# A change to a kernel

A Trainium2 kernel in raw Bass. Each change is traced through the code before it is run; then its result is given, and at the end why.

## The inputs

From the reference program:

~~~python
kernel_name = 'mk_adaln_attn_ffn_d1_seqx_r8_ba4d8b'
~~~

The reference program's inputs, by name, type and shape:

~~~text
x: float32 [8, 128, 512]
itok_B_0_23: int32 [8]
itok_B_4_50: int32 [8]
L0_cond_W: float32 [512, 512]
L0_cond_b: float32 [512]
L0_cond_lora_As: float32 [32, 512, 16]
L0_cond_lora_Bs: float32 [32, 16, 512]
L0_attn_scales_q: float32 [4, 4096]
L0_attn_scales_k: float32 [4, 1024]
L0_attn_scales_v: float32 [4, 1024]
L0_attn_scales_o: float32 [32, 512]
L0_attn_qw_q: int32 [512, 4096]
L0_attn_qw_k: int32 [512, 1024]
L0_attn_qw_v: int32 [512, 1024]
L0_attn_qw_o: int32 [4096, 512]
L0_cond2_A: float32 [64, 512, 16]
L0_cond2_B: float32 [64, 16, 512]
L0_ffn_gamma: float32 [512]
L0_ffn_beta: float32 [512]
L0_ffn_w1: float32 [512, 512]
L0_ffn_b1: float32 [512]
L0_ffn_w3: float32 [512, 512]
L0_ffn_b3: float32 [512]
~~~

## The kernel

This version passes the check below. Parts that the changes do not touch are left out, as marked.

~~~python
import concourse.bass as bass
from concourse import mybir
from contextlib import ExitStack
import numpy as np
F32 = mybir.dt.float32
F32R = mybir.dt.float32r
BF16 = mybir.dt.bfloat16
F16 = mybir.dt.float16
I32 = mybir.dt.int32
ALU = mybir.AluOpType
ACT = mybir.ActivationFunctionType
AX = mybir.AxisListType
P = 128
B = 8
D = 512
T = B * P
C = D // P
NH, NKV = 32, 8
REP = NH // NKV
R = 16
HALF = T // 2
HB = B // 2
ZERO = 8.0
SCALE = float(1.0 / np.sqrt(np.float32(P)))
MASKED = -3.0e38
MAGIC = 12582912.0
HALF_ZERO = 1536.0
# ... lines 28 to 33 stand in the diff
def shape_constants():
    t = np.zeros((P, K_END), np.float32)
    t[:, K_ID:K_ID + P] = np.eye(P, dtype=np.float32)
    inv = (np.float32(1.0) / np.power(np.float32(10000.0), np.arange(0, P, 2, dtype=np.float32) / np.float32(P)))
    ang = (np.arange(P, dtype=np.float32)[None, :] * inv.astype(np.float32)[:, None]).astype(np.float32)
    t[:, K_COS:K_COS + P] = np.concatenate([np.cos(ang), np.cos(ang)], 0)
    t[:, K_SIN:K_SIN + P] = np.concatenate([-np.sin(ang), np.sin(ang)], 0)
    t[:, K_TRI:K_TRI + P] = np.where(np.arange(P)[:, None] >= np.arange(P)[None, :], 0.0, MASKED)
    t[:, K_ONE:K_ONE + P] = 1.0
    t[:, K_BLK:K_BLK + B] = np.arange(P)[:, None] // R == np.arange(B)[None, :]
    t[:, K_MAG] = HALF_MAGIC
    t[:, K_PAR:K_PAR + 2] = np.arange(P)[:, None] // R % 2 == np.arange(2)[None, :]
    return t
def build(nc, x, ids_a, ids_b, W, bias, lora_a, lora_b, sc_q, sc_k, sc_v, sc_o, qw_q, qw_k, qw_v, qw_o,
# ... lines 48 to 50 left out
    with ctx:
        ctx.enter_context(nc.allow_non_contiguous_dma(reason="a bias of 512 values, one per partition"))
        def sb(name, shape, dt=F32):
            return ctx.enter_context(nc.sbuf_tensor(name, shape, dt))
        def sem(name):
            return ctx.enter_context(nc.semaphore(name))
        consts = sb("consts", [P, K_END])
        ident, ones = consts[:, K_ID:K_ID + P], consts[:, K_ONE:K_ONE + P]
        tri = consts[:, K_TRI:K_TRI + P]
        cos, sin = consts[:, K_COS:K_COS + P], consts[:, K_SIN:K_SIN + P]
        low_mask = consts[:, K_BLK:K_BLK + B]
        magic = consts[:, K_MAG:K_MAG + 1]
        parity = consts[:, K_PAR:K_PAR + 2]
        ident_b = sb("ident_b", [P, P], BF16)
        ident_h = sb("ident_h", [P, P], F16)
# ... lines 66 to 79 stand in the diff
        kT = sb("kT", [P, T])
        qT = sb("qT", [P, 2, T])
        v_now = sb("v_now", [P, B, P])
        raw_q = sb("raw_q", [P, 2, HALF])
        raw_k = sb("raw_k", [P, 2, HALF])
        raw_v = sb("raw_v", [P, 2, HALF])
        swap_q = sb("swap_q", [P, 2, HALF])
        swap_k = sb("swap_k", [P, 2, HALF])
        rope_c = sb("rope_c", [P, 2, HALF])
        rope_s = sb("rope_s", [P, 2, HALF])
        probs = sb("probs", [P, 2, 2, HALF])
        probsT = sb("probsT", [P, 2, HALF])
        so_cols = sb("so_cols", [P, NH, C])
        so_now = sb("so_now", [P, 2, C])
        sc_cols = sb("sc_cols", [P, NH + 2 * NKV, C])
        sc_now = sb("sc_now", [P, 4, C])
        negmax = sb("negmax", [P, 2, HB])
# ... lines 97 to 102 stand in the diff
        ff_row = sb("ff_row", [P, 2, D])
        rows = sb("rows", [P, 3, D])
        w_q = sb("w_q", [P, 4, D], BF16)
        y_qT = sb("y_qT", [P, 2, 2, C, P], BF16)
        WT = sb("WT", [P, C, D])
        low_bT = sb("low_bT", [P, C, P])
        low_aT = sb("low_aT", [P, D])
        low_gT = sb("low_gT", [P, D])
        low_sum = sb("low_sum", [P, 2])
        squares = sb("squares", [P, HB])
        b3_col = sb("b3_col", [P, C])
        v_flat = v_now[:, :, :].rearrange("p b n -> p (b n)")
        eight = [stage[:, b, :] for b in range(4)] + [raw_v[:, 0, :], raw_v[:, 1, :], v_flat[:, 0:D], v_flat[:, D:2 * D]]
        x_nat = eight
        W_nat = [raw_q[:, 0, :], raw_q[:, 1, :], raw_k[:, 0, :], raw_k[:, 1, :]]
        lA = qT[:, 0, 0:C * P].rearrange("p (c n) -> p c n", c=C)
        lB = qT[:, 0, C * P:C * P + D]
        nA = qT[:, 1, 0:C * P].rearrange("p (c n) -> p c n", c=C)
        nB = qT[:, 1, C * P:C * P + D]
        uT = raw_v[:, 0, 0:2 * P]
# ... lines 123 to 129 left out
        q_flat = qT[:, :, :].rearrange("p a (b i) -> p (a b) i", i=D)
        y_ln = eight
        resid = [q_flat[:, b, :] for b in range(4)] + [WT[:, b, :] for b in range(4)]
        y_tmp, y_h, y_g = (raw_q, raw_k), rope_c, rope_s
        y_out = [t[:, f, :] for t in (probsT, swap_q, swap_k, probs[:, 1, :, :]) for f in range(2)]
        ids = sb("ids", [1, 2, B], I32)
        stats = sb("stats", [P, B, 6])
        moments = sb("moments", [P, B, 2])
        var = sb("var", [P, B])
        std = sb("std", [P, B])
        rstd = sb("rstd", [P, 3, B])
        y_max = sb("y_max", [P, 2, B])
        y_scale = sb("y_scale", [P, 2, B])
        y_inv = sb("y_inv", [P, 2, B])
        pair = [ctx.enter_context(nc.psum_tensor(f"pair{n}", [P, 2, HALF], F32)) for n in range(3)]
        flow = [ctx.enter_context(nc.psum_tensor(f"flow{n}", [P, HALF], F32)) for n in range(2)]
        banks = [pair[n // 2][:, n % 2, :] for n in range(6)] + [flow[0][:, :], flow[1][:, :]]
        d_const, d_la, d_na, d_bias = sem("d_const"), sem("d_la"), sem("d_na"), sem("d_bias")
        d_w = [sem(f"d_w{n}") for n in range(C)]
        d_x = [sem(f"d_x{b}") for b in range(B)]
        d_tables = sem("d_tables")
        d_ids = sem("d_ids")
        d_sc, d_rows = sem("d_sc"), sem("d_rows")
        d_ff = [sem(f"d_ff{k}") for k in range(2 * C)]
        d_wk, d_wv, d_wq, d_wo = sem("d_wk"), sem("d_wv"), sem("d_wq"), [sem("d_wo0"), sem("d_wo1")]
        d_out = [sem("d_out0"), sem("d_out1")]
        consts_made, dve_own = sem("consts_made"), sem("dve_own")
        xT_done, xT_act, xT_dve = sem("xT_done"), sem("xT_act"), sem("xT_dve")
# ... lines 158 to 164 stand in the diff
        lowT_done, lowT_kept = sem("lowT_done"), sem("lowT_kept")
        early_proj, early_first, early_added = sem("early_proj"), sem("early_first"), sem("early_added")
        early_swap_q, early_swap_k = sem("early_swap_q"), sem("early_swap_k")
        early_cos, early_sin, early_scales = sem("early_cos"), sem("early_sin"), sem("early_scales")
        step_done, act_drained, dve_drained = sem("step_done"), sem("act_drained"), sem("dve_drained")
        swapped_q, swapped_k = sem("swapped_q"), sem("swapped_k")
        q_cos, q_sin, q_roped = sem("q_cos"), sem("q_sin"), sem("q_roped")
        k_cos, k_sin, k_roped = sem("k_cos"), sem("k_sin"), sem("k_roped")
        wk_made, wv_made, wq_made, wo_made = sem("wk_made"), sem("wv_made"), sem("wq_made"), sem("wo_made")
        q_scale_set, k_scale_set, v_scale_set = sem("q_scale_set"), sem("k_scale_set"), sem("v_scale_set")
        vT_done, v_kept = sem("vT_done"), sem("v_kept")
# ... lines 176 to 197 left out
        Q, K, V, O = "q", "k", "v", "o"
# ... lines 199 to 247 left out
        STRIP = 2 * R
        STRIPS = [slice(STRIP * q, STRIP * q + STRIP) for q in range(HB)]
        def lora_place(b):
            a = STRIP * (b % HB) + R * (b // HB)
            return slice(a, a + R)
# ... lines 253 to 256 left out
        RESID = [banks[3], banks[7]] + [banks[4]] * (B - 2)
        LATE_OUT = 4
        def turned_rows(m, b):
            return banks[3 if m and b < B - 1 else 1][:, 0:C * P // 2].bitcast(F16)
        def layer_bank(m, b):
            return banks[((5, 5), (6, 7))[m][b % 2]]
        def rounded_rows(m, b):
            return y_tmp[m][:, b % 2, :].bitcast(F16).rearrange("p (n h) -> p n h", h=2)[:, :, 0]
# ... lines 265 to 277 left out
        half = [slice(0, HALF), slice(HALF, T)]
        def linear_bank(k):
            return banks[k]
        def early_bank(u, j):
            return banks[(j % 2, j, (j + 2) % 4)[(u == 2, u < 2, u == 3).index(True)]]
        def raw(kind):
            return {K: raw_k, V: raw_v}.get(kind, raw_q)
        def early_home(kind, f):
            return raw_v[:, 1, :] if kind == Q and f else raw(kind)[:, f, :]
        def flat(ap):
            return ap.rearrange("p f n -> p (f n)")
# ... lines 289 to 298 left out
        def _(sp):
            for m, chosen in enumerate((ids_a, ids_b)):
                sp.dma_start(ids[0:1, m, :], chosen.unsqueeze(0)).then_inc(d_ids, 16)
            for c in range(C):
                sp.dma_start(W_nat[c], W[seq(c), :]).then_inc(d_w[c], 16)
            sp.wait_ge(d_ids, 32)
            for b in range(B):
                ia = sp.value_load(ids[0:1, 0, b:b + 1], min_val=0, max_val=lora_a.shape[0] - 1)
                sp.dma_start(lA[:, :, lora_place(b)],
                             lora_a[bass.ds(ia, 1), :, :].rearrange("a (c p) r -> p (a c) r", p=P)).then_inc(d_la, 16)
                sp.dma_start(lB[lora_place(b), :],
                             lora_b[bass.ds(ia, 1), :, :].rearrange("a r o -> (a r) o")).then_inc(d_la, 16)
            def load_kv(g):
                wait(sp, wk_made, g)
                wait(sp, wv_made, g)
                for j, (w, landed) in enumerate(((qw_k, d_wk), (qw_v, d_wv))):
                    sp.dma_start(wkv_i[:, j, :, :], w[:, bass.ds(g * P, P)].rearrange("(c p) n -> p c n", p=P)).then_inc(landed, 16)
# ... lines 316 to 324 left out
            for b in range(B):
                ib = sp.value_load(ids[0:1, 1, b:b + 1], min_val=0, max_val=low_a.shape[0] - 1)
                sp.dma_start(nA[:, :, b * R:(b + 1) * R],
                             low_a[bass.ds(ib, 1), :, :].rearrange("a (c p) r -> p (a c) r", p=P)).then_inc(d_na, 16)
                sp.dma_start(nB[b * R:(b + 1) * R, :],
# ... lines 330 to 332 left out
            def swap_half(kind, u, f, *before):
                into, done = (swap_k, early_swap_k) if kind == K else (swap_q, early_swap_q)
# ... lines 335 to 337 left out
                for a, b in ((0, P // 2), (P // 2, 0)):
                    sp.dma_start(into[a:a + P // 2, f, :], early_home(kind, f)[b:b + P // 2, :]).then_inc(done, 16)
            def swap(into, source, done):
                for a, b in ((0, P // 2), (P // 2, 0)):
                    sp.dma_start(into[a:a + P // 2, :, :], source[b:b + P // 2, :, :]).then_inc(done, 16)
# ... lines 343 to 352 left out
            swap(swap_q, raw_q, swapped_q)
            def body(g, first, last, loads=True):
                for h in range(REP):
# ... lines 356 to 360 left out
                    if present(h, (Q, 3), first, last):
                        sp.wait_ge(dve_drained, drains_by(g, h, (Q, 3), first, last))
                        wait(sp, q_sin, 2 * n + 2)
                        swap(swap_q, raw_q, swapped_q)
                    if h == 1 and not last:
# ... lines 366 to 369 left out
                        swap(swap_k, raw_k, swapped_k)
# ... lines 371 to 375 left out
            for b in range(B):
# ... lines 377 to 381 left out
            for s in d_out:
                sp.wait_ge(s, 16 * (B // 2))
        @block.gpsimd
        def _(pool):
            pool.wait_ge(d_x[1], 16)
            for b in range(HB, B):
                pool.dma_start(x_nat[b], x[b, :, :]).then_inc(d_x[b], 16)
            pool.dma_start(sc_nat[:, 0:P], sc_q.rearrange("g (h n) -> (g h) n", n=P)).then_inc(d_sc, 16)
            for j, s in enumerate((sc_k, sc_v)):
                pool.dma_start(sc_nat[0:C * NKV, (1 + j) * P:(2 + j) * P],
                             s.rearrange("g (h n) -> (g h) n", n=P)).then_inc(d_sc, 16)
            pool.dma_start(so_nat, sc_o).then_inc(d_sc, 16)
# ... lines 394 to 400 stand in the diff
            pool.tensor_copy(so_now[:, 0:1, :], so_cols[:, 0:1, :]).then_inc(so_set, 1)
            def early_part(table, source, into, f, done):
                pool.tensor_tensor(per_seq(into[:, f, :]), per_seq(source), on_each_seq(table), ALU.mult).then_inc(done, 1)
            def early_add(count, f, target, parts, done):
                pool.wait_ge(early_cos, count)
                pool.wait_ge(early_sin, count)
                pool.tensor_tensor(target[:, half[f]], parts[0][:, f, :], parts[1][:, f, :], ALU.add).then_inc(done, 1)
            pool.wait_ge(early_added, 3)
            pool.wait_ge(ffq_made, 4)
            early_part(cos, raw_k[:, 0, :], k_turned, 0, early_cos)
            pool.wait_ge(early_swap_k, 32)
# ... lines 412 to 418 left out
            early_add(2, 0, qT[:, 0, :], (rope_c, rope_s), q_roped)
            pool.wait_ge(early_added, 9)
            early_part(cos, raw_k[:, 1, :], k_turned, 1, early_cos)
# ... lines 422 to 428 left out
            early_add(4, 1, qT[:, 0, :], (rope_c, rope_s), q_roped)
            copy_scale(0, 2, q_scale_set)
            def body(g, first, last):
                for h in range(REP):
                    n = REP * g + h
                    ahead = not (last and h == 3)
                    def q_part(table, source, into, ready, done, f):
                        pool.wait_ge(*ready)
                        wait(pool, q_roped, 2 * n + f + 1)
                        pool.tensor_tensor(per_seq(into[:, f, :]), per_seq(source[:, f, :]), on_each_seq(table), ALU.mult).then_inc(done, 1)
                    def q_cosine(f):
                        ready = (early_added, 15) if first and h == 0 else (dve_drained, drains_by(g, h - 1, (Q, 3), first, last))
                        q_part(cos, raw_q, rope_c, ready, q_cos, f)
                    def q_sine(f):
                        q_part(sin, swap_q, rope_s, (swapped_q, 32 * n + 32), q_sin, f)
                    def q_add(f):
                        pool.wait_ge(q_cos, 2 * n + f + 1)
                        pool.wait_ge(q_sin, 2 * n + f + 1)
                        pool.tensor_tensor(qT[:, (h + 1) % 2, half[f]], rope_c[:, f, :], rope_s[:, f, :], ALU.add).then_inc(q_roped, 1)
                    def k_cosine(f):
                        pool.wait_ge(swapped_k, 32 * g + 32)
                        pool.tensor_tensor(per_seq(raw_k[:, f, :]), per_seq(raw_k[:, f, :]), on_each_seq(cos), ALU.mult).then_inc(k_cos, 1)
                    def k_sine(f):
                        pool.wait_ge(swapped_k, 32 * g + 32)
                        pool.tensor_tensor(per_seq(swap_k[:, f, :]), per_seq(swap_k[:, f, :]), on_each_seq(sin), ALU.mult).then_inc(k_sin, 1)
                    def k_add(f):
# ... lines 455 to 457 left out
                        pool.tensor_tensor(kT[:, half[f]], raw_k[:, f, :], swap_k[:, f, :], ALU.add).then_inc(k_roped, 1)
                    def normalise(f):
                        pool.wait_ge(inv_done, 2 * n + f + 1)
                        pr = per_seq(probs[:, 0, f, :])
                        pool.tensor_tensor(pr, pr, rowinv[:, f, :].unsqueeze(2).broadcast_to([P, HB, P]), ALU.mult).then_inc(probs_done, 1)
# ... lines 463 to 500 left out
            pool.tensor_tensor(low_gT[:, :], low_aT[:, :], rows[:, 0, :], ALU.mult).then_inc(low_scaled, 1)
            pool.tensor_copy(ident_h[:, :], ident).then_inc(half_made, 1)
            def add_bias(b):
                pool.wait_ge(ff_scaled[0], b + 1)
                pool.tensor_tensor(y_h[:, b % 2, :], y_h[:, b % 2, :], rows[:, 2, :], ALU.add).then_inc(b1_added, 1)
            def add_residual(b):
                pool.wait_ge(ff_scaled[1], b + 1)
                pool.wait_ge(res_kept, b + 1)
                pool.tensor_tensor(y_out[b], probs[:, 0, b % 2, :], resid[b], ALU.add).then_inc(out_made, 1)
# ... lines 510 to 522 left out
        def _(act):
            act.dma_start(consts[:, 0:P], const_dram[:, 0:P]).then_inc(d_const, 16)
            for b in range(HB):
                act.dma_start(x_nat[b], x[b, :, :]).then_inc(d_x[b], 16)
# ... lines 527 to 530 left out
            act.activation(std[:, 0:1], ident[:, 0:1], ACT.Exp).then_inc(table_set, 1)
            def keep_x(b, bank):
                act.wait_ge(xT_done, b + 1)
                act.activation(accT[:, :, seq(b)], bank.rearrange("p (c n) -> p c n", c=C), ACT.Copy).then_inc(xT_act, 1)
            for k in range(C):
                load_ff(k)
                keep_x(k, banks[k])
            def keep_weights(k):
                m, oc = k // C, k % C
                act.wait_ge(ffT_done, k // 2 + 1)
                act.activation(ffT[:, m, :, oc * P:(oc + 2) * P].rearrange("p c (k n) -> p c k n", k=2),
                               banks[7 - k // 2 % 2].bitcast(BF16).rearrange("p (k c n) -> p c k n", k=2, c=C),
                               ACT.Copy).then_inc(ffT_kept, 1)
# ... lines 544 to 550 stand in the diff
                m, c = k // C, k % C
                act.wait_ge(ff_top, k + 1)
                act.activation(w_nat[k], w_nat[k], ACT.Identity, bias=magic, scale=ff_inv[:, m, c:c + 1]).then_inc(ff_rounded, 1)
            def take_weights(k):
                act.wait_ge(ff_clipped, k + 1)
                act.activation(w_rounded[k], w_nat[k], ACT.Copy, bias=-HALF_MAGIC).then_inc(ffq_made, 1)
            keep_x(4, banks[4])
            keep_x(6, banks[6])
            act.wait_ge(d_tables, 16)
            round_weights(0)
            for k in range(4):
                round_weights(k + 1)
                take_weights(k)
            def dequant(dst, src, made):
                act.activation(dst, src, ACT.Copy, bias=-ZERO).then_inc(made, 1)
            def dequant_kv(g, j):
                landed, made = ((d_wk, wk_made), (d_wv, wv_made))[j]
                act.wait_ge(landed, 16 * g + 16)
                dequant(wkv[:, j, :, :], wkv_i[:, j, :, :], made)
            def dequant_q(g, slot):
                act.wait_ge(d_wq, 16 * g + 16)
                dequant(wq[:, slot % 2, :, :], wq_i[:, :, slot * P:(slot + 1) * P], wq_made)
            def early(kind, u, f, n=0):
                act.wait_ge(early_proj, 4 * u + 1)
                act.activation(early_home(kind, f), early_bank(u, 0), ACT.Copy,
                               scale=sc_now[:, scale_slot(kind, n), 0:1]).then_inc(early_first, 1)
            def early_wide(kind, u, into, n=0):
                act.wait_ge(early_proj, 4 * u + 1)
                act.activation(flat(raw(kind)[:, :, :]), flat(into[:, :, :]), ACT.Copy,
                               scale=sc_now[:, scale_slot(kind, n), 0:1]).then_inc(early_first, 1)
            def exps(n, f, bank):
                act.wait_ge(negmax_done, 2 * n + f + 1)
                for b in range(HB):
                    e = act.activation(probs[:, 0, f, seq(b)], bank[:, seq(b)], ACT.Exp,
                                       bias=negmax[:, f, b:b + 1], accum_out=rowsum[:, f, b:b + 1])
                e.then_inc(exp_done, 1)
            keep_weights(0)
# ... lines 588 to 594 stand in the diff
            take_weights(5)
            dequant_kv(0, 0)
            dequant_q(0, 0)
            round_weights(7)
            take_weights(6)
            act.wait_ge(early_scales, 3)
            take_weights(7)
            early(K, 0, 0)
            keep_weights(4)
            keep_weights(6)
            dequant_kv(0, 1)
            dequant_q(0, 1)
# ... lines 607 to 629 left out
            def body(g, first, last):
                for h in range(REP):
                    n = REP * g + h
                    def drain_first(kind, n):
                        act.wait_ge(step_done, steps_by(g, h, (kind, 0), first, last))
                        act.activation(flat(raw(kind)[:, :, :]), flat(pair[pair_of(h, (kind, 0), last)][:, :, :]), ACT.Copy,
                                       scale=sc_now[:, scale_slot(kind, h), 0:1]).then_inc(act_drained, 1)
# ... lines 637 to 647 left out
                    def keep_upper_context(f):
                        act.wait_ge(pv_done, 2 * n + f + 1)
                        act.activation(ctx_hi[:, h % 2, half[f]], flow[f][:, :], ACT.Copy).then_inc(ctx_kept, 1)
# ... lines 651 to 696 left out
            act.activation(low_sum[:, 1:2], low_sum[:, 0:1], ACT.Copy, scale=-1.0 / D).then_inc(low_mean, 1)
            act.wait_ge(low_mean, 1)
            act.activation(low_aT[:, :], low_aT[:, :], ACT.Identity, bias=low_sum[:, 1:2]).then_inc(low_centred, 1)
            act.activation(std[:, 0:1], ident[:, 0:1], ACT.Sqrt).then_inc(table_set, 1)
            act.wait_ge(d_rows, 64)
            for c in range(C):
                act.wait_ge(lowh_done, HB * (c + 1))
                act.activation(accT[:, c, :], accT[:, c, :], ACT.Identity, bias=b3_col[:, c:c + 1]).then_inc(b3_added, 1)
            for k in range(HB, B):
# ... lines 706 to 709 left out
            act.activation(y_inv[:, 1, 0:1], ident[:, 0:1], ACT.Gelu).then_inc(table_set, 1)
# ... lines 711 to 713 left out
            def keep_yT(m, b):
                act.wait_ge(yT_done[m], b + 1)
                act.activation(y_qT[:, m, b % 2, :, :], turned_rows(m, b).rearrange("p (c n) -> p c n", c=C),
                               ACT.Copy, bias=-HALF_ZERO).then_inc(yT_kept[m], 1)
            def round_rows(m, b):
                act.wait_ge(top_found[m], b + 1)
                src = y_g[:, b % 2, :] if m else y_ln[b]
                act.activation(y_tmp[m][:, b % 2, :], src, ACT.Identity, bias=magic,
                               scale=y_inv[:, m, b:b + 1]).then_inc(rounded[m], 1)
# ... lines 723 to 776 left out
        def _(dve):
            own = [0]
            def link(ins):
                own[0] += 1
                ins.then_inc(dve_own, 1)
                dve.wait_ge(dve_own, own[0])
            dve.memset(ffT[:, 0, 0, :], 0.0).then_inc(blank_made, 1)
            dve.wait_ge(d_const, 16)
            dve.tensor_copy(ident_b[:, :], ident).then_inc(consts_made, 1)
            def find_scale(k):
                m, c = k // C, k % C
                src, scale, inv = w_nat[k], ff_scale[:, m, c:c + 1], ff_inv[:, m, c:c + 1]
                dve.wait_ge(d_ff[k], 16)
                link(dve.tensor_reduce(inv, src, AX.X, ALU.max, apply_absolute_value=True))
                link(dve.tensor_scalar(scale, inv, 1.0 / QMAX, TINY, ALU.mult, ALU.max))
                dve.reciprocal(inv, scale).then_inc(ff_top, 1)
                dve.tensor_scalar(diag[:, m, seq(c)], ident, scale, None, ALU.mult).then_inc(diag_made, 1)
            def clip_weights(k):
                dve.wait_ge(ff_rounded, k + 1)
                dve.tensor_scalar(w_nat[k], w_nat[k], HALF_MAGIC + QMAX, HALF_MAGIC - QMAX, ALU.min, ALU.max).then_inc(ff_clipped, 1)
# ... lines 797 to 805 stand in the diff
                for j in range(2):
                    a = P + C * NKV * j
                    dve.tensor_copy(sc_cols[:, NH + NKV * j:NH + NKV * (j + 1), :],
                                    banks[6][:, a:a + C * NKV].rearrange("p (g h) -> p h g", g=C)).then_inc(scT_kept, 1)
                a = P + 2 * C * NKV
                dve.tensor_copy(so_cols[:, :, :], banks[6][:, a:a + C * NH].rearrange("p (c h) -> p h c", c=C)).then_inc(scT_kept, 1)
            def keep_lora_rows():
# ... lines 813 to 843 stand in the diff
            def early_groups(kind, u, f, n=0):
                into = early_home(kind, f)
                dve.wait_ge(early_first, u + 1)
                for j in range(1, C):
                    dve.wait_ge(early_proj, 4 * u + j + 1)
                    if j > 1:
                        dve.wait_ge(early_added, 3 * u + j - 1)
                    dve.scalar_tensor_tensor(out=into, in0=early_bank(u, j), scalar=sc_now[:, scale_slot(kind, n), j:j + 1], in1=into,
                                             op0=ALU.mult, op1=ALU.add).then_inc(early_added, 1)
            def early_wide(kind, u, pairs, n=0, then=None):
                into = flat(raw(kind)[:, :, :])
                dve.wait_ge(early_first, u + 1)
                for j in range(1, C):
                    dve.wait_ge(early_proj, 4 * u + j + 1)
                    if j > 1:
                        dve.wait_ge(early_added, 3 * u + j - 1)
                    dve.scalar_tensor_tensor(out=into, in0=flat(pairs[j][:, :, :]), scalar=sc_now[:, scale_slot(kind, n), j:j + 1],
                                             in1=into, op0=ALU.mult, op1=ALU.add).then_inc(early_added, 1)
                    if then:
                        then(j)
            def maxima(n, f, last_head=False):
                dve.wait_ge(scores_done, 2 * n + f + 1)
                dve.tensor_reduce(negmax[:, f, :], per_seq(score_bank(f, last_head)), AX.X, ALU.max, negate=True).then_inc(negmax_done, 1)
# ... lines 867 to 874 stand in the diff
            early_wide(V, 5, V_PAIRS)
            maxima(0, 1)
            def body(g, first, last):
                for h in range(REP):
                    n = REP * g + h
                    def inverse(f):
                        dve.wait_ge(exp_done, 2 * n + f + 1)
                        dve.reciprocal(rowinv[:, f, :], rowsum[:, f, :]).then_inc(inv_done, 1)
                    def drain(kind, j):
                        if not present(h, (kind, j), first, last):
                            return
# ... lines 886 to 891 left out
                        into = flat(raw(kind)[:, :, :])
                        dve.scalar_tensor_tensor(out=into, in0=flat(pair[pair_of(h, (kind, j), last, first)][:, :, :]),
                                                 scalar=sc_now[:, scale_slot(kind, h), j:j + 1], in1=into,
                                                 op0=ALU.mult, op1=ALU.add).then_inc(dve_drained, 1)
                    def add_output(c):
# ... lines 897 to 904 left out
                        dve.scalar_tensor_tensor(out=a, in0=flat(pair[pair_of(h, (O, c), last, first)][:, :, :]),
                                                 scalar=so_now[:, (h if c == 0 else h - 1) % 2, c:c + 1],
                                                 in1=a, op0=ALU.mult, op1=ALU.add).then_inc(dve_drained, 1)
                    def split_context(f):
                        dve.wait_ge(ctx_kept, 2 * n + f + 1)
                        dve.tensor_tensor(ctx_lo[:, h % 2, half[f]], flow[f][:, :], ctx_hi[:, h % 2, half[f]],
                                          ALU.subtract).then_inc(ctx_split, 1)
# ... lines 912 to 937 left out
                    if last and h == 0:
                        dve.tensor_reduce(low_sum[:, 0:1], low_aT[:, :], AX.X, ALU.add).then_inc(low_summed, 1)
# ... lines 940 to 949 left out
            for i, c in enumerate(range(1, C)):
# ... lines 951 to 953 left out
                dve.scalar_tensor_tensor(out=a, in0=flat(pair[TAIL_PAIR[c]][:, :, :]), scalar=so_now[:, (NH - 1) % 2, c:c + 1],
                                         in1=a, op0=ALU.mult, op1=ALU.add).then_inc(dve_drained, 1)
            dve.wait_ge(lowh_done, HB * C)
            dve.tensor_tensor(low_h.rearrange("p (j n) -> p j n", j=2), flow[0][:, 0:2 * P].rearrange("p (j n) -> p j n", j=2),
                              parity.unsqueeze(2).broadcast_to([P, 2, P]), ALU.mult).then_inc(lowh_kept, 1)
# ... lines 959 to 964 left out
            for b in evens:
                ins = dve.bn_aggr(moments[:, b, :], stats[:, b, :])
                if b == evens[-1]:
                    link(ins)
            by_parity = var[:, :].rearrange("p (q j) -> p j q", j=2)
            dve.tensor_scalar(by_parity[:, 0, :], moments[:, :, 1].rearrange("p (q j) -> p j q", j=2)[:, 0, :], EPS, None, ALU.add)
            dve.wait_ge(squares_done, HB)
            link(dve.tensor_scalar(by_parity[:, 1, :], squares[:, :], 1.0 / D, EPS, ALU.mult, ALU.add))
            dve.tensor_scalar(rstd[:, 2, :], var[:, :], 0.5, None, ALU.mult).then_inc(var_done, 1)
            dve.wait_ge(std_done, 1)
            link(dve.reciprocal(rstd[:, 0, :], std[:, :]))
            link(dve.tensor_tensor(rstd[:, 1, :], rstd[:, 0, :], rstd[:, 0, :], ALU.mult))
            link(dve.tensor_tensor(rstd[:, 1, :], rstd[:, 1, :], rstd[:, 2, :], ALU.mult))
            link(dve.tensor_scalar(rstd[:, 1, :], rstd[:, 1, :], -1.0, 1.5, ALU.mult, ALU.add))
            link(dve.tensor_tensor(rstd[:, 0, :], rstd[:, 0, :], rstd[:, 1, :], ALU.mult))
            dve.wait_ge(d_rows, 64)
            def norm(b):
                dve.wait_ge(scaled_done, b + 1)
                dve.scalar_tensor_tensor(out=y_ln[b], in0=SCALED[b], scalar=rstd[:, 0, LOW_ORDER[b]:LOW_ORDER[b] + 1], in1=rows[:, 1, :],
                                         op0=ALU.mult, op1=ALU.add).then_inc(ln_done, 1)
            def find_top(m, b):
# ... lines 986 to 989 left out
                top = y_max[:, m, b:b + 1]
                link(dve.tensor_reduce(top, y_g[:, b % 2, :] if m else y_ln[b], AX.X, ALU.max, apply_absolute_value=True))
                link(dve.tensor_scalar(y_scale[:, m, b:b + 1], top, 1.0 / QMAX, TINY, ALU.mult, ALU.max))
                dve.reciprocal(y_inv[:, m, b:b + 1], y_scale[:, m, b:b + 1]).then_inc(top_found[m], 1)
            def scale_product(m, b):
# ... lines 995 to 1000 left out
                dve.scalar_tensor_tensor(out=out, in0=layer_bank(m, b), scalar=y_scale[:, m, b:b + 1],
                                         in1=ff_row[:, m, :], op0=ALU.mult, op1=ALU.mult).then_inc(ff_scaled[m], 1)
            def add_residual(b):
                dve.wait_ge(ff_scaled[1], b + 1)
                dve.wait_ge(res_kept, b + 1)
                dve.tensor_tensor(y_out[b], probs[:, 0, b % 2, :], resid[b], ALU.add).then_inc(out_late, 1)
# ... lines 1007 to 1051 left out
        def _(pe):
# ... lines 1053 to 1056 left out
            def turn_x(b, bank):
                pe.wait_ge(d_x[b], 16)
                if b >= C:
                    pe.wait_ge(WT_dve, b - C + 1)
                for c in range(C):
                    mm = pe.transpose(bank[:, seq(c)], x_nat[b][:, seq(c)], ident)
# ... lines 1063 to 1071 left out
            def turn_W(o):
                pe.wait_ge(d_w[o], 16)
                for c in range(C):
                    mm = pe.transpose(banks[4 + o][:, seq(c)], W_nat[o][:, seq(c)], ident)
                mm.then_inc(WT_done, 1)
            def turn_scales():
                pe.wait_ge(xT_act, 6)
                pe.wait_ge(d_sc, 64)
                pe.transpose(banks[6][:, 0:P], sc_nat[:, 0:P], ident)
                for j in range(2):
                    a = P + C * NKV * j
                    pe.transpose(banks[6][:, a:a + C * NKV], sc_nat[0:C * NKV, (1 + j) * P:(2 + j) * P],
                                 ident[0:C * NKV, 0:C * NKV])
                for c in range(C):
                    a = P + 2 * C * NKV + NH * c
                    mm = pe.transpose(banks[6][:, a:a + NH], so_nat[:, seq(c)], ident[0:NH, 0:NH])
# ... lines 1088 to 1097 left out
            def linear(k):
                f, o = k // C, k % C
                for c in range(C):
                    pe.matmul(linear_bank(k), WT[:, c, seq(o)], accT[:, c, half[f]], start=(c == 0), stop=(c == C - 1))
            def linear_lora(f):
                pe.wait_ge(u_kept, 1)
                for s in range(HB):
                    wait(pe, strips_done, C * (HB * f + s))
                    for o in range(C):
                        q = (o + s) % HB
                        mm = pe.matmul(linear_bank(C * f + o)[:, seq(q)], lB[STRIPS[q], seq(o)], uT[STRIPS[q], seq(f)],
                                       start=False, stop=True, skip_group_check=True)
                        mm.then_inc(strips_done, 1)
            def linear_part(k, b):
                pe.wait_ge(WT_dve, k + 1)
                pe.wait_ge(xT_act, max(b, k) + 1)
                for c in range(C):
                    pe.matmul(linear_bank(k)[:, seq(b)], WT[:, c, seq(k)], accT[:, c, seq(b)],
# ... lines 1116 to 1128 left out
            linear_part(0, 2)
            linear_part(1, 2)
            linear_part(0, 3)
            linear_part(1, 3)
            for b in range(HB, B):
                turn_x(b, banks[b])
            linear(2)
            linear(3)
            turn_scales()
            pe.wait_ge(xT_dve, 2)
            pe.wait_ge(consts_made, 2)
# ... lines 1140 to 1147 stand in the diff
                    freed, count = {2: ((early_first, 2), (early_added, 4), (early_first, 3), (early_added, 7)),
                                    3: ((ffrow_kept, 1), (ffrow_kept, 2), (early_added, 8), (early_added, 9))}.get(
                                        u, ((early_first, u),) + ((early_added, 3 * (u - 1) + 1), (early_added, 3 * (u - 1) + 2), (early_added, 3 * (u - 1) + 3)))[j]
                    wait(pe, freed, count)
                    if u == 2:
                        pe.wait_ge(lo_made, C + j + 1)
                    w = {K: wkv[:, 0, j, :], V: wkv[:, 1, j, :]}.get(kind)
                    if w is None:
                        w = wq[:, n, j, :]
                    pe.matmul(early_bank(u, j), w, h_hi[:, j, half[f]], start=True, stop=False)
                    pe.matmul(early_bank(u, j), w, h_lo[:, j, half[f]], start=False, stop=True).then_inc(early_proj, 1)
            def scores(f, par, bank, masked=False):
                if not masked:
                    pe.matmul(bank, ident_b[:, :], on_each_seq(tri_b[:, :]), start=True, stop=False)
                for b in range(HB):
                    t = seq(HB * f + b)
                    mm = pe.matmul(bank[:, seq(b)], qT[:, par, t], kT[:, t], start=False, stop=(b == HB - 1), skip_group_check=masked)
                mm.then_inc(scores_done, 1)
            def turn_values(f, bank):
                for b in range(HB):
                    mm = pe.transpose(bank[:, seq(b)], raw_v[:, f, seq(b)], ident)
                mm.then_inc(vT_done, 1)
            def double_step(into, w, upper, lower):
                for f in range(2):
                    pe.matmul(into[:, f, :], w, upper[:, half[f]], start=True, stop=False)
                    mm = pe.matmul(into[:, f, :], w, lower[:, half[f]], start=False, stop=True)
                mm.then_inc(step_done, 1)
            def early_wide(kind, j, into):
                w = wkv[:, 1, j, :] if kind == V else wq[:, 1, j, :]
                for f in range(2):
                    pe.matmul(into[:, f, :], w, h_hi[:, j, half[f]], start=True, stop=False)
# ... lines 1179 to 1184 stand in the diff
            early_project(K, 0, 0)
            turn_weights(4)
            turn_weights(6)
            pe.wait_ge(wq_made, 1)
            early_project(Q, 1, 0)
            pe.wait_ge(ffT_kept, 4)
            linear(6)
            linear(7)
            linear_lora(1)
            pe.wait_ge(diag_made, 2 * C)
            for m in range(2):
                pe.wait_ge(early_added, 5 + m)
                pe.matmul(banks[2 + m], ones, diag[:, m, :], start=True, stop=True).then_inc(ffrow_done, 1)
# ... lines 1198 to 1212 left out
            for j in range(3):
                pe.wait_ge(early_added, 13 + j)
                early_wide(V, j, V_PAIRS[j])
                if j == 0:
                    pe.wait_ge(d_na, 16 * 2 * B)
                    for c in range(C):
                        mm = pe.transpose(banks[7][:, seq(c)], nB[:, seq(c)], ident)
# ... lines 1220 to 1223 left out
            for c in range(C):
                mm = pe.transpose(banks[6][:, seq(c)], nA[:, c, :], ident)
# ... lines 1226 to 1234 left out
            def body(g, first, last):
                for h in range(REP):
# ... lines 1237 to 1246 left out
                    def project(kind, j):
# ... lines 1248 to 1252 left out
                        w = {Q: wq[:, h % 2, j, :], K: wkv[:, 0, j, :], V: wkv[:, 1, j, :]}[kind]
                        free_pair(kind, j)
                        double_step(pair[pair_of(h, (kind, j), last, first)], w, h_hi[:, j, :], h_lo[:, j, :])
# ... lines 1256 to 1264 left out
                    def turn_probs(f):
# ... lines 1266 to 1268 left out
                        for b in range(HB):
                            mm = pe.transpose(flow[f][:, seq(b)], probs[:, 0, f, seq(b)], ident)
# ... lines 1271 to 1366 left out
            def turn_residual(b):
# ... lines 1368 to 1375 left out
                for c in range(C):
                    mm = pe.transpose(RESID[b][:, seq(c)], accT[:, c, seq(LOW_ORDER[b])], ident)
                mm.then_inc(resT_done, 1)
            def turn_rows(m, b):
# ... lines 1380 to 1382 left out
                if m == 1 and b == B - 1:
                    pe.wait_ge(yT_kept[0], B)
# ... lines 1385 to 1457 left out
def kernel(**inputs):
# ... lines 1459 to 1466 left out
    out = nc.dram_tensor("out", (B, P, D), F32, kind="ExternalOutput").ap()
# ... lines 1468 to 1470 left out
~~~

## The check

Each version is built for the chip and then run in the instruction-level simulator with its race detector on. The run must end, and the outputs must be finite and agree with the reference within bounds. A version can fail by a data race, a semaphore race, a deadlock, NaN or inf, wrong values, a read of memory that it has not written, or a refusal by the build. The simulator fills memory that was never written with NaN and refuses most reads of bytes that still belong to an earlier tile.

## Change 1, to the kernel above

~~~diff
--- before.py
+++ after.py
@@ -28,6 +28,10 @@
 HALF_MAGIC = MAGIC + 26112.0
 QMAX = 127.0
 EPS = 1e-5
+PEAK_X, PEAK_W, PEAK_BIAS, PEAK_A, PEAK_B, N_PEAKS = 0, 1, 2, 3, 4, 5
+BOUND_LEAST, BOUND_MOST = 2.0 ** -100, 2.0 ** 126
+EXPONENT_BITS = 0x7F800000
+UNIT_OF_BOUND = 2.0 ** -14
 TINY = 1e-8
 K_ID, K_COS, K_SIN, K_TRI, K_ONE, K_BLK = 0, P, 2 * P, 3 * P, 4 * P, 5 * P
 K_MAG, K_PAR, K_END = K_BLK + B, K_BLK + B + 1, K_BLK + B + 3
@@ -66,14 +70,15 @@
         tri_b = sb("tri_b", [P, P], BF16)
         lora_parity = sb("lora_parity", [P, 2])
         accT = sb("accT", [P, C, T])
-        h_hi = sb("h_hi", [P, C, T], F32R)
-        h_lo = sb("h_lo", [P, C, T], F32R)
+        h_hi = sb("h_hi", [P, C, T], F16)
+        h_lo = sb("h_lo", [P, C, T], F16)
+        h_scaled = sb("h_scaled", [P, C, HALF])
         ctx_hi = sb("ctx_hi", [P, 2, T], F32R)
         ctx_lo = sb("ctx_lo", [P, 2, T], F32R)
         wkv_i = sb("wkv_i", [P, 2, C, P], I32)
-        wkv = sb("wkv", [P, 2, C, P], F32R)
+        wkv = sb("wkv", [P, 2, C, P], F16)
         wq_i = sb("wq_i", [P, C, REP * P], I32)
-        wq = sb("wq", [P, 2, C, P], F32R)
+        wq = sb("wq", [P, 2, C, P], F16)
         wo_i = sb("wo_i", [P, 2, D], I32)
         wo = sb("wo", [P, 2, D], F32R)
         stage = sb("stage", [P, 4, HALF])
@@ -97,6 +102,14 @@
         rowsum = sb("rowsum", [P, 2, HB])
         rowinv = sb("rowinv", [P, 2, HB])
         bias_col = sb("bias_col", [P, C])
+        bias_gained = sb("bias_gained", [P, C])
+        x_peaks, W_peaks = sb("x_peaks", [P, 3]), sb("W_peaks", [P, 2])
+        peaks = sb("peaks", [P, N_PEAKS])
+        peak_diag = sb("peak_diag", [N_PEAKS, N_PEAKS])
+        peak_top = sb("peak_top", [N_PEAKS, 1])
+        tops = sb("tops", [P, N_PEAKS])
+        bound = sb("bound", [P, 1])
+        unit, gain = sb("unit", [P, 1]), sb("gain", [P, 1])
         ffT = sb("ffT", [P, 2, C, D], BF16)
         ff_scale = sb("ff_scale", [P, 2, C])
         ff_inv = sb("ff_inv", [P, 2, C])
@@ -158,7 +171,10 @@
         WT_done, WT_dve = sem("WT_done"), sem("WT_dve")
         scT_done, scT_kept = sem("scT_done"), sem("scT_kept")
         u_done, u_kept, strips_done = sem("u_done"), sem("u_kept"), sem("strips_done")
-        hi_made, lo_made = sem("hi_made"), sem("lo_made")
+        h_gained, hi_made, lo_made = sem("h_gained"), sem("hi_made"), sem("lo_made")
+        peaks_made, peaks_turned = sem("peaks_made"), sem("peaks_turned")
+        tops_made, tops_spread = sem("tops_made"), sem("tops_spread")
+        gain_made, scales_in_unit = sem("gain_made"), sem("scales_in_unit")
         ff_top, ff_rounded, ff_clipped = sem("ff_top"), sem("ff_rounded"), sem("ff_clipped")
         ffq_made, ffT_done, ffT_kept = sem("ffq_made"), sem("ffT_done"), sem("ffT_kept")
         diag_made, ffrow_done, ffrow_kept = sem("diag_made"), sem("ffrow_done"), sem("ffrow_kept")
@@ -394,7 +410,7 @@
             pool.dma_start(bias_col[:, :], bias.rearrange("(c p) -> p c", p=P)).then_inc(d_bias, 16)
             def copy_scale(slot, column, made):
                 pool.tensor_copy(sc_now[:, slot:slot + 1, :], sc_cols[:, bass.ds(column, 1), :]).then_inc(made, 1)
-            pool.wait_ge(scT_kept, 4)
+            pool.wait_ge(scales_in_unit, 1)
             copy_scale(2, NH, early_scales)
             copy_scale(3, NH + NKV, early_scales)
             pool.tensor_copy(sc_now[:, 0:2, :], sc_cols[:, 0:2, :]).then_inc(early_scales, 1)
@@ -544,7 +560,10 @@
             def keep_upper(k):
                 f, c = k // C, k % C
                 act.wait_ge(strips_done, C * (HB * f + HB - 1) + c + 1)
-                act.activation(h_hi[:, c, half[f]], linear_bank(k), ACT.Identity, bias=bias_col[:, c:c + 1]).then_inc(hi_made, 1)
+                if f:
+                    act.wait_ge(lo_made, c + 1)
+                act.activation(h_scaled[:, c, :], linear_bank(k), ACT.Identity, bias=bias_gained[:, c:c + 1],
+                               scale=gain[:, 0:1]).then_inc(h_gained, 1)
             for k in range(C, 2 * C):
                 load_ff(k)
             def round_weights(k):
@@ -588,7 +607,7 @@
             round_weights(5)
             take_weights(4)
             keep_weights(2)
-            act.wait_ge(d_bias, 16)
+            act.wait_ge(gain_made, 1)
             for k in range(C):
                 keep_upper(k)
             round_weights(6)
@@ -797,9 +816,48 @@
             def keep_x(b, bank):
                 dve.wait_ge(xT_done, b + 1)
                 dve.tensor_copy(accT[:, :, seq(b)], bank.rearrange("p (c n) -> p c n", c=C)).then_inc(xT_dve, 1)
+            def peak(into, source, *landed):
+                for w in landed:
+                    dve.wait_ge(w, 16)
+                return dve.tensor_reduce(into, source, AX.X, ALU.max, apply_absolute_value=True)
+            def peak_of_weights(i):
+                peak(W_peaks[:, i:i + 1], flat((raw_q, raw_k)[i][:, :, :]), d_w[2 * i], d_w[2 * i + 1])
+            def peaks_of_x():
+                peak(x_peaks[:, 0:1], stage[:, :, :].rearrange("p b n -> p (b n)"), *d_x[0:HB])
+            def peaks_of_late_x():
+                peak(x_peaks[:, 1:2], flat(raw_v[:, :, :]), d_x[4], d_x[5])
+                link(peak(x_peaks[:, 2:3], v_flat, d_x[6], d_x[7]))
+                peak(peaks[:, PEAK_X:PEAK_X + 1], x_peaks[:, :])
+                peak(peaks[:, PEAK_W:PEAK_W + 1], W_peaks[:, :])
+                peak(peaks[:, PEAK_BIAS:PEAK_BIAS + 1], bias_col[:, :], d_bias)
+            def peaks_of_adapters():
+                dve.wait_ge(d_la, 16 * 2 * B)
+                peak(peaks[:, PEAK_A:PEAK_B + 1], qT[:, 0, :].rearrange("p (m n) -> p m n", m=2)).then_inc(peaks_made, 1)
+            def spread_tops():
+                dve.wait_ge(peaks_turned, 1)
+                link(dve.tensor_reduce(peak_top[:, :], banks[5][0:N_PEAKS, 0:P], AX.X, ALU.max))
+                dve.tensor_scalar(peak_diag[:, :], ident[0:N_PEAKS, 0:N_PEAKS], peak_top[:, 0:1], None, ALU.mult).then_inc(tops_made, 1)
+            def make_gain():
+                def top(n):
+                    return tops[:, n:n + 1]
+                dve.wait_ge(tops_spread, 1)
+                link(dve.tensor_copy(tops[:, :], banks[5][:, P:P + N_PEAKS]))
+                link(dve.tensor_scalar(bound[:, :], top(PEAK_A), top(PEAK_B), 2.0 * R, ALU.mult, ALU.mult))
+                link(dve.tensor_scalar(bound[:, :], bound[:, :], top(PEAK_W), top(PEAK_X), ALU.add, ALU.mult))
+                link(dve.tensor_scalar(bound[:, :], bound[:, :], float(D), top(PEAK_BIAS), ALU.mult, ALU.add))
+                link(dve.tensor_scalar(bound[:, :], bound[:, :], BOUND_MOST, BOUND_LEAST, ALU.min, ALU.max))
+                link(dve.tensor_scalar(bound[:, :].bitcast(I32), bound[:, :].bitcast(I32), EXPONENT_BITS, None, ALU.bitwise_and))
+                link(dve.tensor_scalar(unit[:, :], bound[:, :], UNIT_OF_BOUND, None, ALU.mult))
+                link(dve.reciprocal(gain[:, :], unit[:, :]))
+                dve.tensor_scalar(bias_gained[:, :], bias_col[:, :], gain[:, 0:1], None, ALU.mult).then_inc(gain_made, 1)
+                dve.wait_ge(scT_kept, 4)
+                by_column = sc_cols[:, :, :].rearrange("p h c -> p (h c)")
+                dve.tensor_scalar(by_column, by_column, unit[:, 0:1], None, ALU.mult).then_inc(scales_in_unit, 1)
             for c in range(C):
                 dve.wait_ge(WT_done, c + 1)
                 dve.tensor_copy(WT[:, :, seq(c)], banks[4 + c].rearrange("p (c n) -> p c n", c=C)).then_inc(WT_dve, 1)
+                if c in (1, 2):
+                    peak_of_weights(c - 1)
             def keep_scales():
                 dve.wait_ge(scT_done, 1)
                 dve.tensor_scalar(sc_cols[:, 0:NH, :], banks[6][:, 0:P].rearrange("p (g h) -> p h g", g=C), SCALE, None, ALU.mult).then_inc(scT_kept, 1)
@@ -813,31 +871,46 @@
                 dve.wait_ge(u_done, HB)
                 dve.tensor_tensor(uT.rearrange("p (j n) -> p j n", j=2), banks[4][:, 0:2 * P].rearrange("p (j n) -> p j n", j=2),
                                   lora_parity[:, :].unsqueeze(2).broadcast_to([P, 2, P]), ALU.mult).then_inc(u_kept, 1)
-            def keep_rest(k):
+            def make_upper(k):
+                f, c = k // C, k % C
+                dve.wait_ge(h_gained, k + 1)
+                dve.tensor_copy(h_hi[:, c, half[f]], h_scaled[:, c, :]).then_inc(hi_made, 1)
+            def make_lower(k):
                 f, c = k // C, k % C
                 dve.wait_ge(hi_made, k + 1)
-                dve.scalar_tensor_tensor(out=h_lo[:, c, half[f]], in0=linear_bank(k), scalar=bias_col[:, c:c + 1],
-                                         in1=h_hi[:, c, half[f]], op0=ALU.add, op1=ALU.subtract).then_inc(lo_made, 1)
+                dve.tensor_tensor(h_lo[:, c, half[f]], h_scaled[:, c, :], h_hi[:, c, half[f]], ALU.subtract).then_inc(lo_made, 1)
+            def split_half(f):
+                make_upper(C * f)
+                for k in range(C * f, C * f + C):
+                    if k < C * f + C - 1:
+                        make_upper(k + 1)
+                    make_lower(k)
             dve.wait_ge(d_tables, 16)
             dve.tensor_scalar(lora_parity[:, :], parity, 2.0, None, ALU.mult).then_inc(mask_made, 1)
             dve.tensor_copy(tri_b[:, :], consts[:, K_TRI:K_TRI + P]).then_inc(consts_made, 1)
             dve.wait_ge(mask_made, 1)
             find_scale(0)
+            peaks_of_x()
             keep_x(5, banks[5])
             keep_x(7, banks[7])
             find_scale(1)
-            for k in range(2, 5):
+            for k in range(2, 4):
                 clip_weights(k - 2)
                 find_scale(k)
+            peaks_of_late_x()
+            clip_weights(2)
+            find_scale(4)
             clip_weights(3)
+            keep_scales()
+            peaks_of_adapters()
+            clip_weights(4)
             find_scale(5)
-            keep_scales()
-            clip_weights(4)
+            spread_tops()
             keep_lora_rows()
+            make_gain()
             find_scale(6)
             clip_weights(5)
-            for k in range(C):
-                keep_rest(k)
+            split_half(0)
             find_scale(7)
             clip_weights(6)
             clip_weights(7)
@@ -867,8 +940,7 @@
             dve.wait_ge(early_scales, 3)
             early_groups(K, 0, 0)
             early_groups(Q, 1, 0)
-            for k in range(C, 2 * C):
-                keep_rest(k)
+            split_half(1)
             early_groups(K, 2, 1)
             early_groups(Q, 3, 1)
             early_wide(Q, 4, Q_PAIRS, n=1, then=lambda j: maxima(0, 0) if j == 1 else None)
@@ -1140,8 +1212,12 @@
             turn_weights(0)
             pe.wait_ge(d_la, 16 * 2 * B)
             lora_rows()
+            pe.wait_ge(peaks_made, 1)
+            pe.transpose(banks[5][0:N_PEAKS, 0:P], peaks[:, :], ident).then_inc(peaks_turned, 1)
             pe.wait_ge(scT_kept, 4)
             turn_weights(2)
+            pe.wait_ge(tops_made, 1)
+            pe.matmul(banks[5][:, P:P + N_PEAKS], ones[0:N_PEAKS, :], peak_diag[:, :], start=True, stop=True).then_inc(tops_spread, 1)
             linear_lora(0)
             def early_project(kind, u, f, n=0):
                 for j in range(C):
@@ -1179,6 +1255,7 @@
                     mm = pe.matmul(into[:, f, :], w, h_lo[:, j, half[f]], start=False, stop=True)
                 mm.then_inc(early_proj, 1)
             linear(4)
+            pe.wait_ge(gain_made, 1)
             linear(5)
             pe.wait_ge(lo_made, C)
             pe.wait_ge(wk_made, 1)
~~~

### Trace

1. Hunks in order.
 - Constants: five peak indices, clamp limits, an exponent mask, `UNIT_OF_BOUND`.
 - Buffers: `h_hi`, `h_lo`, `wkv`, `wq` become F16; `h_scaled [P, C, HALF]` is new.
 - Small tiles: `bias_gained`, `x_peaks`, `W_peaks`, `peaks`, `peak_diag`, `peak_top`, `tops`, `bound`, `unit`, `gain`.
 - Seven semaphores, from `h_gained` to `scales_in_unit`.
 - Pool: the scale copies wait for `scales_in_unit`.
 - ACT: `keep_upper` writes `h_scaled` with gain; the `d_bias` wait becomes `gain_made`.
 - DVE: peak reductions, `spread_tops`, `make_gain`, `split_half`, and a new order of weight work.
 - PE: a transpose and a matmul in `banks[5]`, and a `gain_made` wait before `linear(5)`.

2. Space. `h_hi` and `h_lo` fall from 16 KiB to 8 KiB each per partition; `wkv` and `wq` fall by 2 KiB each. `h_scaled` adds 8 KiB and the small tiles little. The total shrinks.

3. Operand types. Every printed matmul on `wkv` or `wq` pairs them with `h_hi` or `h_lo`, so both sides are F16; the output weights `wo` stay with F32R contexts. Dequantised values (integers minus 8) are small and exact in F16. No write to the buffers made F16 here goes to PSUM.

4. Weight peaks. `peak_of_weights(0)` runs at c=1 and reads `raw_q` after `d_w[0]`, `d_w[1]`; `peak_of_weights(1)` at c=2 reads `raw_k` after `d_w[2]`, `d_w[3]`. Could a projection overwrite them? The first printed ACT write to `raw_k` waits `early_proj`, which follows `lo_made` >= 4, far later on the DVE queue. That closes it.

5. x peaks. `peaks_of_x` reads `stage` after `d_x[0..3]`. Is `stage` reused early? The definition of `w_nat` and the body of `load_ff` are left out; ACT issues `load_ff(4..7)` after its first four `keep_x`. If `w_nat[4..7]` lay in `stage`, that DMA would be unordered with this reduction. The printed lines neither show nor exclude it, so it remains a risk, not a finding. `peaks_of_late_x` reads `raw_v` and `v_flat` after `d_x[4..7]`. The printed first overwrite is `uT` in `keep_lora_rows`, later on the same DVE.

6. Adapter peaks. `qT[:, 0, :]` split m=2 is exactly `lA` and `lB`. `lora_place` gives b=0: 0..15, b=3: 96..111, b=4: 16..31, b=7: 112..127, so all 128 places are written. `d_la` >= 256 is the full count of sixteen DMAs. No unwritten byte is reduced.

7. Same-engine reads. The Trainium skill's VectorE page warns that a `[P,1]` statistic used by the next op without a semaphore is stale. In `peaks_of_late_x` the third reduction is linked, and DVE is a strict FIFO, so columns 0 and 1 and `W_peaks` are complete too. `peaks` is read only by PE, after `peaks_made` on its last writer. `peak_top` is linked before `peak_diag`. Every step of `make_gain` through `gain` is linked before the next reads it. `make_lower` waits `hi_made` >= k+1 before reading `h_hi`. All columns of `peaks` have a writer.

8. Bank 5. PE has waited `xT_dve` >= 2, so `keep_x(5, banks[5])` is over before the transpose. DVE reads `[0:5, 0:128]` after `peaks_turned`; the matmul to columns 128:133 follows `tops_made`, which follows that read. DVE reads those columns after `tops_spread`, and `linear(5)` waits `gain_made`. Between them `lora_rows` feeds bank 4, as the DVE read of `u` shows; `turn_weights` uses 7 and 6; `linear_lora(0)` uses 0..3. PE and DVE never meet in bank 5.

9. Shapes. Transposing `[128, 5]` gives `[5, 128]`. `ones[0:5, :]` against the 5x5 diagonal gives `[128, 5]`, each column one top. `consts_made` >= 2 follows DVE's `d_tables` wait, so `ones` has landed.

10. Deadlock, first part. DVE runs scale 0, 1, clip 0, scale 2, clip 1, scale 3, clip 2, scale 4, clip 3. ACT's round(1), take(0), up to round(4), take(3) need `ff_top` 2..5 and `ff_clipped` 1..4, all supplied in that order. `keep_scales` needs `scT_done`; PE issues it after `xT_act` 6, and ACT's six copies precede its first round. `peaks_made` then frees PE's transpose.

11. Deadlock, second part. `clip_weights(4)` needs round(4), available after scale 4. `turn_weights(2)` needs at most weights 0..3 taken, supplied by clip 3. `spread_tops` gets `peaks_turned`, PE gets `tops_made`, DVE does `keep_lora_rows` from the earlier `u_done`, then gets `tops_spread`. ACT's take(4) and keep_weights(2) precede its `gain_made` wait and need nothing later. After that, keep_upper 0..3 need strips from `linear_lora(0)`, freed by `u_kept`. `split_half(0)` gets `h_gained` 1..4; scale 7 follows it and frees round(7). `early_scales` follows `scales_in_unit`. No cycle appears.

12. Reuse of `h_scaled`. For k=4, ACT waits `lo_made` >= 1, meaning both readers of c=0 are done; for k=7 it waits 4. `split_half(1)` starts with `h_gained` 5 and ends with `make_lower(7)` at `lo_made` 8. Linear banks are now read by ACT only, and PE's `lo_made` waits imply that read. The issue place of the second four `keep_upper` calls is left out, but `hi_made` depended on that same ACT call before.

13. Arithmetic. The bound is D·X·(W + 2R·A·B) + bias, covering the doubled parity mask and 16 rank terms. With the mantissa masked off, bound/unit is below 2^15 = 32768, inside F16 range. Hi plus lo carries about 22 bits for ordinary values. The clamp keeps `unit` and its reciprocal finite.

14. The mask. `bitwise_and` has I32 on both sides with integer 0x7F800000. The skill's scalar-operand page says bit-vector mode takes the immediate as a raw pattern; how the builder encodes this integer is not printed. The value also survives conversion to fp32 and back to an integer. It is a moderate risk only.

15. Undoing the gain. `sc_cols` holds all q, k, v scales and is multiplied in place by `unit` after `scT_kept` 4; Pool copies only after `scales_in_unit`. `so_cols` is untouched, which is right since contexts return to true size. Bias is multiplied by the gain as well, so the linear output is uniformly scaled. Any hidden other reader of `h_hi` cannot be judged.

16. Weighing. No printed line gives a fault. The riskiest new access is the `stage` read in `peaks_of_x`: its loads are closed by `d_x[0:HB]`, its later reuse rests partly on unseen lines. The mask immediate comes second. The forecast is that the version passes.

Verdict before the run: it passes the check (chance of passing: 77 in 100).

### Result

The version passed the check. It also gave the right result on a Trainium2 chip.

## Why change 1 passed

A near version failed with a data race:

~~~text
PsumBankConflict: PSUM bank conflict (core 0): PE WRITE(pair2) and the earlier DVE READ(pair2) both use PSUM bank 5, partitions 0-31, and nothing orders them: the earlier instruction is DVE instruction #55 and engine PE is only synchronized with DVE instructions through #54.
Prior Instruction I-1934 : DVE TensorCopy wait:S[tops_spread]>=1 out=[dt.float32@tops_set:[[5, 128], [1, 5]]] in=[dt.float32@pair2_set+640:[[1024, 128], [1, 5]]]  update:S[dve_own]++1
[cut]
~~~

From that version to this one:

~~~diff
--- before.py
+++ after.py
@@ -904,9 +904,9 @@
             keep_scales()
             peaks_of_adapters()
+            clip_weights(4)
             find_scale(5)
             spread_tops()
             keep_lora_rows()
             make_gain()
-            clip_weights(4)
             find_scale(6)
             clip_weights(5)
@@ -1256,4 +1256,5 @@
                 mm.then_inc(early_proj, 1)
             linear(4)
+            pe.wait_ge(gain_made, 1)
             linear(5)
             pe.wait_ge(lo_made, C)
~~~

The weakest place is PSUM bank 5, borrowed for the gain. PE writes the tops with `pe.matmul(banks[5][:, P:P + N_PEAKS], ...)`. DVE reads them with `dve.tensor_copy(tops[:, :], banks[5][:, P:P + N_PEAKS])`. Then `linear(5)` writes the same bank, since `linear_bank(5)` is `banks[5]`, the second half of `pair2`.

What keeps it right is `pe.wait_ge(gain_made, 1)` before `linear(5)`. `gain_made` rises on the last of a chain of linked DVE instructions that begins with that copy, so the copy is complete when PE passes the wait.

The near version lacks the wait. Its message names the copy by `wait:S[tops_spread]>=1` and by offset 640 in `pair2`, which is 512 + 128, the column `P` of bank 5. PE was synchronised only through DVE instruction #54 and the copy is #55. #54 is likely the `u_kept` instruction of `keep_lora_rows`, for which `linear_lora(0)` waits. The PE instruction is not named; it is likely the first matmul of `linear(5)`.

The deciding rule is in the message and in the Trainium skill's PSUM page: engines must be ordered by bank and quadrant. The page measures such collisions as a hardware error with wrong data. The chip run of the near version was not run.

The trace in hindsight. The forecast was right. Step 8 decided it: it followed bank 5 from the transpose to the copy and closed the reuse with "`linear(5)` waits `gain_made`", the very line whose absence made the near version race.

No conclusion is false here, but step 7 slips in a count. The linked reduction is the second one in `peaks_of_late_x`, and is the third only if the one in `peaks_of_x` is counted; the ordering that the step draws from it holds.

Step 5 left the layout of `w_nat` open, and the printed text does not fix it; the pass shows no race with the `stage` read in the simulator. Step 14's risk in the integer mask immediate did not come true, as the right result on the chip shows; how the builder encodes this integer is still not printed. Step 11's "at most weights 0..3" rested on the left-out body of `turn_weights`, and step 12 on the left-out place of the second four `keep_upper` calls.

To carry over. When a change borrows a PSUM bank for a small extra result, find the next matmul into that bank and check that PE waits on a semaphore raised at or after the other engine's last read of it. A wait met by an earlier instruction of that engine is not enough.
